# A change to a kernel

A Trainium2 kernel in raw Bass for eight cores. Each change is traced through the code before it is run; then its result is given, and at the end why.

## The inputs

From the reference program:

~~~python
kernel_name = 'mk_seq_postln_d1_jaxref_1024_abcb57'
def setup_inputs(seed: int = 0):
    np.random.seed(seed)
    _w = jnp.asarray
    def _L0_attn_setup():
        import jax, jax.numpy as jnp
        import numpy as np
        NUM_HEADS = 16
        HIDDEN = 1024
        ATTN_DIM = 64
        HEAD_OUT = 64
        OUT_DIM = 1024
        BATCH, SEQ = (2, 2048)
        def _split_heads(y, h):
            b, s, _ = y.shape
            return y.reshape(b, s, h, -1).transpose(0, 2, 1, 3)
        key = jax.random.key(seed)
        ks = jax.random.split(key, 9)
        s_in = 1.0 / np.sqrt(HIDDEN)
        s_o = 1.0 / np.sqrt(NUM_HEADS * HEAD_OUT)
        return {'x': jax.random.normal(ks[0], (BATCH, SEQ, HIDDEN), dtype=jnp.float32), 'Wq': jax.random.uniform(ks[1], (HIDDEN, NUM_HEADS * ATTN_DIM), jnp.float32, -s_in, s_in), 'bq': jax.random.uniform(ks[2], (NUM_HEADS * ATTN_DIM,), jnp.float32, -s_in, s_in), 'Wk': jax.random.uniform(ks[3], (HIDDEN, NUM_HEADS * ATTN_DIM), jnp.float32, -s_in, s_in), 'bk': jax.random.uniform(ks[4], (NUM_HEADS * ATTN_DIM,), jnp.float32, -s_in, s_in), 'Wv': jax.random.uniform(ks[5], (HIDDEN, NUM_HEADS * HEAD_OUT), jnp.float32, -s_in, s_in), 'bv': jax.random.uniform(ks[6], (HIDDEN, NUM_HEADS * HEAD_OUT)[1:], jnp.float32, -s_in, s_in), 'Wo': jax.random.uniform(ks[7], (NUM_HEADS * HEAD_OUT, OUT_DIM), jnp.float32, -s_o, s_o), 'bo': jax.random.uniform(ks[8], (OUT_DIM,), jnp.float32, -s_o, s_o)}
    _L0_attn_in = _L0_attn_setup()
    def _L0_ffn_setup():
        import jax, jax.numpy as jnp
        import numpy as np
        N_EMBD = 1024
        N_STATE = 4096
        key = jax.random.key(seed)
        k_x, k_w1, k_b1, k_w2, k_b2 = jax.random.split(key, 5)
        x = jax.random.normal(k_x, (4, 2048, N_EMBD), dtype=jnp.float32)
        w1 = jax.random.normal(k_w1, (N_EMBD, N_STATE), dtype=jnp.float32) * (1.0 / np.sqrt(N_EMBD))
        b1 = jax.random.normal(k_b1, (N_STATE,), dtype=jnp.float32) * 0.02
        w2 = jax.random.normal(k_w2, (N_STATE, N_EMBD), dtype=jnp.float32) * (1.0 / np.sqrt(N_STATE))
        b2 = jax.random.normal(k_b2, (N_EMBD,), dtype=jnp.float32) * 0.02
        return {'x': x, 'w1': w1, 'b1': b1, 'w2': w2, 'b2': b2}
    _L0_ffn_in = _L0_ffn_setup()
    _d = {
        "L0_attn_x": _L0_attn_in["x"],
        "L0_attn_Wq": _L0_attn_in["Wq"],
        "L0_attn_bq": _L0_attn_in["bq"],
        "L0_attn_Wk": _L0_attn_in["Wk"],
        "L0_attn_bk": _L0_attn_in["bk"],
        "L0_attn_Wv": _L0_attn_in["Wv"],
        "L0_attn_bv": _L0_attn_in["bv"],
        "L0_attn_Wo": _L0_attn_in["Wo"],
        "L0_attn_bo": _L0_attn_in["bo"],
        "L0_ffn_w1": _L0_ffn_in["w1"],
        "L0_ffn_b1": _L0_ffn_in["b1"],
        "L0_ffn_w2": _L0_ffn_in["w2"],
        "L0_ffn_b2": _L0_ffn_in["b2"],
    }
    _x0 = _d["L0_attn_x"]
    _d["L0_attn_x"] = jax.random.normal(jax.random.fold_in(jax.random.key(seed), 1), (8, 4096, 1024), dtype=_x0.dtype)
    del _x0
    return _d
~~~

## The kernel

This version passes the check below. Parts that the changes do not touch are left out, as marked.

~~~python
import numpy as np
from contextlib import ExitStack
import concourse.bass as bass
import concourse.mybir as mybir
from concourse.bass_utils import run_bass_kernel_spmd
F32 = mybir.dt.float32
BF16 = mybir.dt.bfloat16
AF = mybir.ActivationFunctionType
ALU = mybir.AluOpType
AXX = mybir.AxisListType.X
S = 4096
E = 1024
NP = 8
NQ = 8
NHC = 32
NDS = 16
ND = NQ * NP * NDS
NES = 8
NW = 10
NWB = 96
VW = 32 * 192
LAG = 2
EPS = 1e-5
SCALE = 0.125
U_T, U_F1, U_F2, U_END = 64, 80, 336, 592
QUOTA = [4] * 16 + [0, 0] + [4] * 52 + [64, 4, 4, 30] + [4] * 53 + [6]
L_GELU = (70, 73)
START = 4
KG = 7 * 8
NG = 52
G_T, G_F1, G_F2 = 8, 12, 44
CUM = [sum(QUOTA[:i + 1]) for i in range(len(QUOTA))]
def due(u):
    return next(i for i, c in enumerate(CUM) if c >= u)
def group_base(pq):
    return KG + NG * pq
def f2_order():
    seq = [(0, h) for h in range(LAG)]
    for h in range(LAG, NHC):
        seq += [(1, h - LAG), (0, h)]
    return seq + [(1, h) for h in range(NHC - LAG, NHC)]
F2_SEQ = f2_order()
F2_ENDS = (F2_SEQ.index((0, NHC - 1)) + 1, 64)
CHUNKS = [("x", 0), ("q", 0), ("q", 1), ("v", 0), ("v", 1), ("x", 1), ("x", 2), ("x", 3),
          ("k", 0), ("k", 1), ("x", 4), ("x", 5), ("x", 6), ("x", 7)]
ACT_CASTS = {-1: (0, 1, 2), 1: (3,), 4: (4,), 7: (5, 6), 11: (7, 8), 15: (9, 10), 19: (11,),
             23: (12,), 27: (13,)}
DVE_CASTS = {-1: (0, 1, 2, 3, 4), 3: (5, 6), 7: (7,), 11: (8,), 15: (9, 10), 19: (11,),
             23: (12,), 27: (13,)}
def build():
    nc = bass.Bass("TRN2", target_bir_lowering=False)
    def dram_in(name, shape):
        return nc.dram_tensor(name, shape, F32, kind="ExternalInput").ap()
# ... lines 54 to 68 left out
    y_d = nc.dram_tensor("y", [S, E], F32, kind="ExternalOutput").ap()
    def scratch(name, shape):
        return nc.dram_tensor(name, shape, BF16, kind="Internal").ap()
# ... lines 72 to 76 left out
    with ExitStack() as st0:
        def SB(*a):
            return st0.enter_context(nc.sbuf_tensor(*a))
        def PS(*a):
            return st0.enter_context(nc.psum_tensor(*a))
        def sem(name):
            return st0.enter_context(nc.semaphore(name))
        ld_c, ld_id = sem("ld_c"), sem("ld_id")
        ld_st = [sem("ld_st0"), sem("ld_st1")]
        act_cast, dve_cast = sem("act_cast"), sem("dve_cast")
        ld_wo = sem("ld_wo")
        q_out = [sem("q_out0"), sem("q_out1")]
        v_out = [sem("v_out0"), sem("v_out1")]
        k_out = [sem("k_out0"), sem("k_out1")]
        cast_w1, cast_w2 = sem("cast_w1"), sem("cast_w2")
        dve_const, dve_xsum, dve_mean = sem("dve_const"), sem("dve_xsum"), sem("dve_mean")
        pe_q, act_q = sem("pe_q"), sem("act_q")
        pe_v, dve_v = sem("pe_v"), sem("dve_v")
        pe_kap, dve_kap = sem("pe_kap"), sem("dve_kap")
        pe_k0, dve_k0 = sem("pe_k0"), sem("dve_k0")
        ld_k = [sem("ld_k0"), sem("ld_k1")]
        ld_v = [sem("ld_v0"), sem("ld_v1")]
        ld_q = [sem(f"ld_q{i}") for i in range(NP)]
        pe_s, act_exp = sem("pe_s"), sem("act_exp")
        pe_pv, pe_o = sem("pe_pv"), sem("pe_o")
        dve_raw, dve_dd = sem("dve_raw"), sem("dve_dd")
        dve_rc, dve_norm = sem("dve_rc"), sem("dve_norm")
        pe_fill, dve_fill = sem("pe_fill"), sem("dve_fill")
        ld_h = [sem("ld_h0"), sem("ld_h1")]
        gp_bo, gp_b2 = sem("gp_bo"), sem("gp_b2")
        dve_st, dve_agg, act_ln, act_rs = sem("dve_st"), sem("dve_agg"), sem("act_ln"), sem("act_rs")
        dve_h1b, gp_h1, dve_y = sem("dve_h1b"), sem("gp_h1"), sem("dve_y")
        ld_w = [sem(f"ld_w{i}") for i in range(NW)]
        pe_w2, act_gelu = sem("pe_w2"), sem("act_gelu")
        out_y = [sem("out_y0"), sem("out_y1")]
        eps_pp = SB("eps_pp", [128, 1], F32)
        idb = SB("idb", [128, 128], BF16)
        bq_pp = SB("bq_pp", [128, 8], F32)
        bk_pp = SB("bk_pp", [128, 8], F32)
        kap_pp = SB("kap_pp", [128, 8], F32)
        b1_pp = SB("b1_pp", [128, NHC], F32)
        xpart = SB("xpart", [128, NQ * 8], F32)
        xmean = SB("xmean", [128, 8], F32)
# ... lines 120 to 127 left out
        with ExitStack() as stA:
            def SBA(*a):
                return stA.enter_context(nc.sbuf_tensor(*a))
# ... lines 131 to 142 left out
        o_sb = [SB(f"o_sb{i}", [128, S], BF16) for i in range(2)]
        wo_sb = SB("wo_sb", [128, 8 * E], BF16)
        es_sb = [SB(f"es_sb{i}", [128, 1024], BF16) for i in range(NES)]
        v_sb = [SB(f"v_sb{i}", [128, VW], BF16) for i in range(2)]
        h_sb = [[SB(f"h_sb{i}_{t}", [128, E], F32) for t in range(4)] for i in range(2)]
        h1b_sb = [SB(f"h1b_sb{i}", [128, E], BF16) for i in range(2)]
        h1T_sb = SB("h1T_sb", [128, 8 * 512], BF16)
        hT_sb = SB("hT_sb", [128, NHC * 512], BF16)
        w_sb = w_lo + [SB(f"w_sb{i}", [128, 1024], BF16) for i in range(6, NW)]
        ps_s = [PS("ps_s0", [128, 1024], F32), PS("ps_s1", [128, 1024], F32)]
        ps_od = [PS("ps_od0", [128, 512], F32), PS("ps_od1", [128, 512], F32)]
        pf = [PS("pf0", [128, 512], F32), PS("pf1", [128, 512], F32)]
        qbank = [ps_s[i // 2][:, (i % 2) * 512:(i % 2 + 1) * 512] for i in range(4)]
        vbank = [ps_od[0], ps_od[1], pf[0], pf[1]]
        def block_starts(J):
            if J >= 128 + START and (J - START) % 128 == 0:
                return J // 128 - 1
            return None
        def chunk_dst(i, half):
            kind, n = CHUNKS[i]
            dst = {"x": xT, "q": wq_sb, "k": wk_sb, "v": wv_sb}[kind]
            return dst[:, n * 4096 + half * 2048: n * 4096 + half * 2048 + 2048]
        def wait_chunk(e, kind, n):
            i = CHUNKS.index((kind, n))
            e.wait_ge(act_cast, i + 1)
            e.wait_ge(dve_cast, i + 1)
        def pe_stage_a(e):
            for st in range(NQ):
                wait_chunk(e, "x", st)
                if st == 0:
                    wait_chunk(e, "q", 1)
                for fc in range(8):
                    n = st * 8 + fc
                    if n >= 4:
                        e.wait_ge(act_q, n - 3)
                    for cc in range(8):
                        m = e.matmul(qbank[n % 4],
                                     wq_sb[:, cc * E + fc * 128: cc * E + (fc + 1) * 128],
                                     xT[:, (st * 8 + cc) * 512:(st * 8 + cc + 1) * 512],
                                     start=(cc == 0), stop=(cc == 7))
                    m.then_inc(pe_q, 1)
                for j in range(4):
                    for half in range(2):
                        n = st * 8 + j * 2 + half
                        if n == 0:
                            wait_chunk(e, "v", 1)
                        if n >= 4:
                            e.wait_ge(dve_v, n - 3)
                        for cc in range(8):
                            x0 = (st * 8 + cc) * 512 + j * 128
                            m = e.matmul(vbank[n % 4][:], xT[:, x0:x0 + 128],
                                         wv_sb[:, cc * E + half * 512: cc * E + (half + 1) * 512],
                                         start=(cc == 0), stop=(cc == 7))
                        m.then_inc(pe_v, 1)
            wait_chunk(e, "k", 1)
            e.wait_ge(dve_mean, 2)
            e.wait_ge(act_q, 64)
            for fc in range(8):
                for cc in range(8):
                    m = e.matmul(ps_s[0][:, fc:fc + 1],
                                 wk_sb[:, cc * E + fc * 128: cc * E + (fc + 1) * 128],
                                 xmean_b[:, cc:cc + 1], start=(cc == 0), stop=(cc == 7))
            m.then_inc(pe_kap, 1)
            for st in range(NQ):
                if st < 4:
                    e.wait_ge(dve_v, 61 + st)
                else:
                    e.wait_ge(dve_k0, st - 3)
                for cc in range(8):
                    m = e.matmul(vbank[st % 4][:], wk_sb[:, cc * E: cc * E + 128],
                                 xT[:, (st * 8 + cc) * 512:(st * 8 + cc + 1) * 512],
                                 start=(cc == 0), stop=(cc == 7))
                m.then_inc(pe_k0, 1)
            e.wait_ge(dve_kap, 1)
            e.wait_ge(dve_k0, 8)
            e.wait_ge(dve_const, 3)
        def pe_kproj(e, J):
            n = J // 2
            p, st = n // 8 + 1, n % 8
            if J % 2 == 0 and n >= 2:
                e.wait_ge(dve_fill, n - 1)
            for cc in range(4 * (J % 2), 4 * (J % 2) + 4):
                m = e.matmul(pf[n % 2][:],
                             wk_sb[:, cc * E + p * 128: cc * E + (p + 1) * 128],
                             xT[:, (st * 8 + cc) * 512:(st * 8 + cc + 1) * 512],
                             start=(cc == 0), stop=(cc == 7))
            if J % 2:
                m.then_inc(pe_fill, 1)
        def pe_scores(e, g):
            pair, kc = g // 32, g % 32
            qc, p = pair // NP, pair % NP
            if kc == 0:
                if qc:
                    e.wait_ge(ld_k[p % 2], 16 * ((pair - NP) // 2 + 1))
                    e.wait_ge(ld_q[p], 16 * qc)
                elif p:
                    e.wait_ge(dve_fill, 8 * p)
            if g >= 2:
                e.wait_ge(act_exp, g - 1)
            for hh in range(2):
                m = e.matmul(ps_s[g % 2][:, hh * 512:(hh + 1) * 512],
                             k_sb[p % 2][hh * 64:(hh + 1) * 64, kc * 128:(kc + 1) * 128],
                             q_sb[hh * 64:(hh + 1) * 64, p * 512:(p + 1) * 512],
                             start=True, stop=True, tile_position=(hh * 64, 0))
            m.then_inc(pe_s, 1)
        def pe_values(e, j):
            pair, dj = j // NDS, j % NDS
            b = pair % 2
            if j == ND - 1:
                e.wait_ge(act_exp, 2 * ND)
            if dj == 0:
                e.wait_ge(ld_v[b], 16 * (pair // 2 + 1))
            for hh in range(2):
                if dj == 0 and pair:
                    e.wait_ge(dve_raw, 2 * (pair - 1) + hh + 1)
                for g in (2 * j, 2 * j + 1):
                    kc = g % 32
                    v0 = kc * 192 + hh * 64
                    m = e.matmul(ps_od[hh][:], v_sb[b][:, v0:v0 + 128],
                                 es_sb[g % NES][:, hh * 512:(hh + 1) * 512],
                                 start=(kc == 0), stop=(kc == 31))
                if hh == 0 and dj == NDS - 1:
                    m.then_inc(pe_o, 1)
            m.then_inc(pe_pv, 1)
        def pe_bank(e, n):
            e.wait_ge(dve_fill, n - 1)
        def pe_post(e, pq):
            base = group_base(pq)
            l = 0
            for tt in range(4):
                for half in range(2):
                    gi = tt * 2 + half
                    for cc in range(8):
                        while l < due(gi * 8 + cc + 1):
                            yield
                            l += 1
                        if cc == 0:
                            pe_bank(e, base + gi)
                        if gi == 0 and cc == 0:
                            e.wait_ge(ld_wo, 16)
                            e.wait_ge(dve_norm, 2 * NP * (pq + 1))
                        m = e.matmul(pf[gi % 2][:],
                                     o_sb[pq % 2][:, cc * 512 + tt * 128: cc * 512 + (tt + 1) * 128],
                                     wo_sb[:, cc * E + half * 512: cc * E + (half + 1) * 512],
                                     start=(cc == 0), stop=(cc == 7))
                    m.then_inc(pe_fill, 1)
            for tt in range(4):
                gi = G_T + tt
                while l < due(U_T + 4 * tt + 4):
                    yield
                    l += 1
                pe_bank(e, base + gi)
                e.wait_ge(dve_h1b, 4 * pq + tt + 1)
                if pq == 0 and tt == 0:
                    e.wait_ge(ld_id, 16)
                tb = pf[gi % 2][:].bitcast(BF16)
                for cc in range(8):
                    m = e.transpose(tb[:, cc * 128:(cc + 1) * 128],
                                    h1b_sb[tt % 2][:, cc * 128:(cc + 1) * 128], idb[:])
                m.then_inc(pe_fill, 1)
            for hc in range(NHC):
                gi = G_F1 + hc
                n = NWB * pq + hc
                for cc in range(8):
                    while l < due(U_F1 + hc * 8 + cc + 1):
                        yield
                        l += 1
                    if cc == 0:
                        pe_bank(e, base + gi)
                        e.wait_ge(ld_w[n % NW], 16 * (n // NW + 1))
                        if hc == 0:
                            e.wait_ge(dve_fill, base + G_F1)
                    m = e.matmul(pf[gi % 2][:], w_sb[n % NW][:, cc * 128:(cc + 1) * 128],
                                 h1T_sb[:, cc * 512:(cc + 1) * 512],
                                 start=(cc == 0), stop=(cc == 7))
                m.then_inc(pe_fill, 1)
            for q4 in range(4):
                tp = q4 // 2
                for i, (ab, hc) in enumerate(F2_SEQ):
                    while l < due(U_F2 + 64 * q4 + i + 1):
                        yield
                        l += 1
                    gi = G_F2 + 2 * q4 + ab
                    n = NWB * pq + NHC + q4 * 16 + hc // 2
                    if hc == 0:
                        pe_bank(e, base + gi)
                    if ab == 0 and hc % 2 == 0:
                        e.wait_ge(ld_w[n % NW], 16 * (n // NW + 1))
                    if q4 == 0 and ab == 0 and hc in (0, 24):
                        e.wait_ge(act_gelu, 2 * pq + 1 + hc // 24)
                    t0 = hc * 512 + (2 * tp + ab) * 128
                    m = e.matmul(pf[gi % 2][:], hT_sb[:, t0:t0 + 128],
                                 w_sb[n % NW][:, (hc % 2) * 512:(hc % 2 + 1) * 512],
                                 start=(hc == 0), stop=(hc == NHC - 1))
                    if hc == NHC - 1:
                        m.then_inc(pe_fill, 1)
                    elif ab == 1 and hc % 2 == 1:
                        m.then_inc(pe_w2, 1)
        def pe_program(e):
            pe_stage_a(e)
            posts = []
            for J in range(ND + 1):
                if J < ND:
                    pe_scores(e, 2 * J)
                    pe_scores(e, 2 * J + 1)
                if J:
                    pe_values(e, J - 1)
                if J < 2 * KG:
                    pe_kproj(e, J)
                pq = block_starts(J)
                if pq is not None:
                    posts.append(pe_post(e, pq))
                for post in posts:
                    next(post, None)
            for post in posts + [pe_post(e, NQ - 1)]:
                for _ in post:
                    pass
        def act_casts(e, n):
            for i in ACT_CASTS.get(n, ()):
                e.wait_ge(ld_st[i % 2], 16 * (i // 2 + 1))
                e.activation(chunk_dst(i, 0), xst[i % 2][:, 0:2048], AF.Copy).then_inc(act_cast, 1)
        def act_stage_a(e):
            act_casts(e, -1)
            e.wait_ge(ld_c, 16 * 6)
            for st in range(NQ):
                if st >= 3:
                    e.wait_ge(q_out[st % 2], 16 * ((st - 1) // 2))
                for fc in range(8):
# ... lines 371 to 375 left out
                    act_casts(e, n)
        def act_exps(e, g):
            if g == 0:
                e.wait_ge(v_out[0], 64)
                e.wait_ge(v_out[1], 64)
            if g >= NES:
                e.wait_ge(pe_pv, (g - NES) // 2 + 1)
            e.wait_ge(pe_s, g + 1)
            e.activation(es_sb[g % NES][:], ps_s[g % 2][:], AF.Exp,
                         scale=SCALE).then_inc(act_exp, 1)
        def act_rstd(e, pq, which, tp):
            n = 4 * pq + 2 * which + tp
            c = which * 4 + tp * 2
            e.wait_ge(dve_agg, 2 * (n + 1))
            e.activation(lnv_sb[:, c:c + 2], bass.AP(mv_sb, 2 * c + 1, [[16, 128], [2, 2]]),
                         AF.Ln, bias=eps_pp[:, 0:1]).then_inc(act_ln, 1)
            e.wait_ge(act_ln, n + 1)
            e.activation(rs_sb[:, c:c + 2], lnv_sb[:, c:c + 2], AF.Exp,
                         scale=-0.5).then_inc(act_rs, 1)
        def act_post(e, pq):
            base = group_base(pq)
            l = 0
            for tp in range(2):
                while l < due(32 * (tp + 1)) + 2:
                    yield
                    l += 1
                act_rstd(e, pq, 0, tp)
            while l < L_GELU[0]:
                yield
                l += 1
            e.wait_ge(dve_fill, base + G_F1 + 24)
            e.activation(hT_sb[:, 0:24 * 512], hT_sb[:, 0:24 * 512], AF.Gelu).then_inc(act_gelu, 1)
            while l < L_GELU[1]:
                yield
                l += 1
            e.wait_ge(dve_fill, base + G_F1 + 32)
            e.activation(hT_sb[:, 24 * 512:], hT_sb[:, 24 * 512:], AF.Gelu).then_inc(act_gelu, 1)
            for tp in range(2):
                while l < due(U_F2 + 128 * (tp + 1)) + 2:
                    yield
                    l += 1
                act_rstd(e, pq, 1, tp)
        def act_program(e):
            act_stage_a(e)
            posts = []
            for J in range(ND + 1):
                if J < ND:
                    act_exps(e, 2 * J)
                    act_exps(e, 2 * J + 1)
                pq = block_starts(J)
                if pq is not None:
                    posts.append(act_post(e, pq))
                for post in posts:
                    next(post, None)
            for post in posts + [act_post(e, NQ - 1)]:
                for _ in post:
                    pass
        def dve_casts(e, n):
            for i in DVE_CASTS.get(n, ()):
                e.wait_ge(ld_st[i % 2], 16 * (i // 2 + 1))
                e.tensor_copy(chunk_dst(i, 1), xst[i % 2][:, 2048:4096]).then_inc(dve_cast, 1)
        def dve_sums(e, st):
            wait_chunk(e, "x", st)
            e.reduce_sum(xpart[:, st * 8:(st + 1) * 8],
                         bass.AP(xT, st * 4096, [[NQ * 4096, 128], [512, 8], [1, 512]]),
                         axis=AXX).then_inc(dve_xsum, 1)
            if st == NQ - 1:
                e.wait_ge(dve_xsum, NQ)
                e.reduce_sum(xmean[:], bass.AP(xpart, 0, [[NQ * 8, 128], [1, 8], [8, NQ]]),
                             axis=AXX).then_inc(dve_mean, 1)
                e.wait_ge(dve_mean, 1)
                e.tensor_scalar(xmean_b[:], xmean[:], 1.0 / S, None,
                                ALU.mult).then_inc(dve_mean, 1)
        def dve_stage_a(e):
# ... lines 450 to 473 left out
            for st in range(NQ):
                e.wait_ge(pe_k0, st + 1)
                e.tensor_scalar(k_sb[0][:, st * 512:(st + 1) * 512], vbank[st % 4][:],
                                bk_pp[:, 0:1], kap_pp[:, 0:1],
                                ALU.add, ALU.subtract).then_inc(dve_k0, 1)
        def dve_kproj(e, n):
            p, st = n // 8 + 1, n % 8
            if p >= 2 and st == 0:
                e.wait_ge(k_out[p % 2], 16 * (p // 2))
            e.wait_ge(pe_fill, n + 1)
            e.tensor_scalar(k_sb[p % 2][:, st * 512:(st + 1) * 512], pf[n % 2][:],
                            bk_pp[:, p:p + 1], kap_pp[:, p:p + 1],
                            ALU.add, ALU.subtract).then_inc(dve_fill, 1)
        def dve_normalize(e, J):
            pair, dj = J // NDS - 1, J % NDS
            if pair < 0 or dj > 2:
                return
            qc, p = pair // NP, pair % NP
            if dj == 0:
                if pair:
                    e.wait_ge(dve_norm, 2 * pair)
                e.wait_ge(pe_o, pair + 1)
                e.tensor_copy(raw_sb[0][:], ps_od[0][:]).then_inc(dve_raw, 1)
                e.wait_ge(pe_pv, NDS * (pair + 1))
                e.tensor_copy(raw_sb[1][:], ps_od[1][:]).then_inc(dve_raw, 1)
                return
            if dj == 1:
                e.wait_ge(dve_raw, 2 * pair + 2)
                e.tensor_copy(dd_sb[0:64, :], raw_sb[0][64:128, :]).then_inc(dve_dd, 1)
                e.tensor_copy(dd_sb[64:128, :], raw_sb[1][0:64, :]).then_inc(dve_dd, 1)
            half = slice((dj - 1) * 256, dj * 256)
            e.wait_ge(dve_dd, 2 * pair + 2)
            e.reciprocal(dd_sb[:, half], dd_sb[:, half]).then_inc(dve_rc, 1)
            if dj == 2:
                if qc >= 2 and p == 0:
                    e.wait_ge(pe_fill, group_base(qc - 2) + G_T)
                e.wait_ge(dve_rc, 2 * (pair + 1))
                for hh in range(2):
                    rows = slice(64 * hh, 64 * hh + 64)
                    e.tensor_tensor(o_sb[qc % 2][rows, p * 512:(p + 1) * 512], raw_sb[hh][rows, :],
                                    dd_sb[rows, :], ALU.mult).then_inc(dve_norm, 1)
        def dve_stats(e, pq, which, tt, half):
            h = h_sb[pq % 2][tt]
            n = 16 * pq + 8 * which + 2 * tt + half
            c = which * 4 + tt
            e.bn_stats(st_sb[:, tt * 12 + half * 6: tt * 12 + half * 6 + 6],
                       h[:, half * 512:(half + 1) * 512]).then_inc(dve_st, 1)
            return n, c
        def dve_mean_var(e, pq, which, tt):
            c = which * 4 + tt
            e.bn_aggr(mv_sb[:, 2 * c:2 * c + 2], st_sb[:, tt * 12:(tt + 1) * 12]).then_inc(dve_agg, 1)
        def dve_apply(e, pq, which, tt):
            c = which * 4 + tt
            h = h_sb[pq % 2][tt]
            e.wait_ge(act_rs, 4 * pq + 2 * which + tt // 2 + 1)
            if which == 0 and tt >= 2:
                e.wait_ge(pe_fill, group_base(pq) + G_T + tt - 1)
            dst, signal = (h, dve_y) if which else (h1b_sb[tt % 2], dve_h1b)
            e.tensor_scalar(dst[:], h[:], mv_sb[:, 2 * c:2 * c + 1], rs_sb[:, c:c + 1],
                            ALU.subtract, ALU.mult).then_inc(signal, 1)
        def dve_transposed(e, pq, tt):
            gi = G_T + tt
            n = group_base(pq) + gi
            e.wait_ge(pe_fill, n + 1)
            e.tensor_copy(bass.AP(h1T_sb, tt * 128, [[4096, 128], [512, 8], [1, 128]]),
                          pf[gi % 2][:].bitcast(BF16).rearrange("p (c t) -> p c t", c=8),
                          ).then_inc(dve_fill, 1)
        def dve_post(e, pq):
# ... lines 542 to 545 left out
            for tt in range(4):
                for half in range(2):
                    gi = 2 * tt + half
                    cols = slice(half * 512, (half + 1) * 512)
                    while l < due(8 * gi + 8):
                        yield
                        l += 1
                    e.wait_ge(pe_fill, base + gi + 1)
                    e.wait_ge(gp_bo, 4 * pq + tt + 1)
                    e.tensor_tensor(h[tt][:, cols], pf[gi % 2][:], h[tt][:, cols],
                                    ALU.add).then_inc(dve_fill, 1)
                    e.wait_ge(dve_fill, base + gi + 1)
                    dve_stats(e, pq, 0, tt, half)
                nst += 2
# ... lines 560 to 573 left out
            for hc in range(NHC):
                gi = G_F1 + hc
                while l < due(U_F1 + 8 * hc + 8):
                    yield
                    l += 1
                e.wait_ge(pe_fill, base + gi + 1)
                e.tensor_scalar(hT_sb[:, hc * 512:(hc + 1) * 512], pf[gi % 2][:],
                                b1_pp[:, hc:hc + 1], None, ALU.add).then_inc(dve_fill, 1)
            for q4 in range(4):
                tp, half = q4 // 2, q4 % 2
                cols = slice(half * 512, (half + 1) * 512)
                for ab in range(2):
                    tt = 2 * tp + ab
                    gi = G_F2 + 2 * q4 + ab
                    while l < due(U_F2 + 64 * q4 + F2_ENDS[ab]):
                        yield
                        l += 1
                    e.wait_ge(pe_fill, base + gi + 1)
                    e.wait_ge(gp_b2, 4 * pq + tt + 1)
                    e.tensor_tensor(h[tt][:, cols], pf[gi % 2][:], h[tt][:, cols],
                                    ALU.add).then_inc(dve_fill, 1)
                    e.wait_ge(dve_fill, base + gi + 1)
                    dve_stats(e, pq, 1, tt, half)
                    nst += 1
                    if half:
                        e.wait_ge(dve_st, nst)
                        dve_mean_var(e, pq, 1, tt)
                if half:
                    for ab in range(2):
                        while l < due(U_F2 + 64 * q4 + 64) + 3 + ab:
                            yield
                            l += 1
                        dve_apply(e, pq, 1, 2 * tp + ab)
        def dve_program(e):
            dve_stage_a(e)
            posts = []
            for J in range(ND + 3):
                dve_normalize(e, J)
                if J < 2 * KG and J % 2:
                    dve_kproj(e, J // 2)
                pq = block_starts(J)
                if pq is not None:
                    posts.append(dve_post(e, pq))
                for post in posts:
                    next(post, None)
            for post in posts + [dve_post(e, NQ - 1)]:
                for _ in post:
                    pass
        def sp_stage_a(e):
            for i, (kind, n) in enumerate(CHUNKS):
# ... lines 624 to 626 left out
                if kind == "x":
                    src = xt_d[n * 128:(n + 1) * 128, :]
                else:
                    w = {"q": wq_d, "k": wk_d, "v": wv_d}[kind]
                    src = bass.AP(w.tensor, n * 512 * E, [[E, 128], [128 * E, 4], [1, E]])
# ... lines 632 to 634 left out
        def sp_constants(e):
            for src, dst in ((bq_d, bq_pp), (bk_d, bk_pp), (b1_d, b1_pp)):
                e.dma_start(dst[:], src).then_inc(ld_c, 16)
            for src, dst in ((bv_d, bv_bc), (bo_d, bo_bc), (b2_d, b2_bc)):
                e.dma_start(dst[:], bass.AP(src.tensor, 0, [[0, 128], [1, E]])).then_inc(ld_c, 16)
        def sp_load_v(e, pair):
            b = pair % 2
            if pair == 0:
                e.wait_ge(v_out[0], 64)
                e.wait_ge(v_out[1], 64)
                e.wait_ge(q_out[0], 16 * 3)
                e.wait_ge(q_out[1], 16 * 4)
            p = pair % NP
            e.dma_start(v_sb[b][:], v_d[p * 128:(p + 1) * 128, :]).then_inc(ld_v[b], 16)
        def sp_attention(e, J):
            pair = J // NDS
            qc, p = pair // NP, pair % NP
            if J % NDS == 0:
                if pair:
                    e.wait_ge(pe_pv, NDS * pair)
                if qc == 0:
                    if p:
                        e.wait_ge(dve_fill, 8 * p)
                    else:
                        e.wait_ge(dve_k0, 8)
                    e.dma_start(k_d[p * 128:(p + 1) * 128, :], k_sb[p % 2][:]).then_inc(k_out[p % 2], 16)
                if pair + 1 < NQ * NP:
                    sp_load_v(e, pair + 1)
                    p1 = (pair + 1) % NP
                    if pair + 1 >= NP:
                        e.wait_ge(k_out[p1 % 2], 16 * (p1 // 2 + 1))
                        e.dma_start(k_sb[p1 % 2][:], k_d[p1 * 128:(p1 + 1) * 128, :]).then_inc(ld_k[p1 % 2], 16)
                if 1 <= pair and (pair - 1) // NP + 1 < NQ:
                    qn, p0 = (pair - 1) // NP + 1, (pair - 1) % NP
                    e.dma_start(q_sb[:, p0 * 512:(p0 + 1) * 512],
                                q_d[qn * 128:(qn + 1) * 128, p0 * 512:(p0 + 1) * 512],
                                ).then_inc(ld_q[p0], 16)
            if J % 128 == 113:
                if qc == 0:
                    e.wait_ge(pe_fill, KG)
                if qc >= 2:
                    e.wait_ge(out_y[qc % 2], 64 * (qc // 2))
                for tt in range(4):
                    t0 = qc * 512 + tt * 128
                    e.dma_start(h_sb[qc % 2][tt][:], x_d[t0:t0 + 128, :]).then_inc(ld_h[qc % 2], 16)
        def sp_post(e, pq):
            l = 0
            for tt in range(4):
                while l < due(U_F2 + 128 * (tt // 2 + 1)) + 4 + tt % 2:
                    yield
                    l += 1
                e.wait_ge(dve_y, 4 * pq + tt + 1)
                t0 = pq * 512 + tt * 128
                e.dma_start(y_d[t0:t0 + 128, :], h_sb[pq % 2][tt][:]).then_inc(out_y[pq % 2], 16)
        def sp_program(e):
            sp_stage_a(e)
            sp_load_v(e, 0)
            posts = []
            for J in range(ND + 1):
                if J < ND:
                    sp_attention(e, J)
                pq = block_starts(J)
                if pq is not None:
                    posts.append(sp_post(e, pq))
                for post in posts:
                    next(post, None)
            for post in posts + [sp_post(e, NQ - 1)]:
                for _ in post:
                    pass
            e.wait_ge(out_y[0], 64 * 4)
            e.wait_ge(out_y[1], 64 * 4)
        def gp_stage_a(e):
            e.dma_start(idb[:], id_d).then_inc(ld_id, 16)
            for st in range(NQ):
                if st:
                    e.wait_ge(act_q, 8 * (st + 1))
# ... lines 711 to 718 left out
            e.dma_start(bass.AP(wo_sb, 0, [[8 * E, 128], [E, 8], [1, E]]),
                        bass.AP(wo_d.tensor, 0, [[E, 128], [128 * E, 8], [1, E]]),
                        ).then_inc(ld_wo, 16)
        def gp_cast(e, i):
            src, dst, signal = (w1_d, w1s_d, cast_w1) if i < 16 else (w2_d, w2s_d, cast_w2)
            r0 = (i % 16) * 256
            e.dma_start(dst[r0:r0 + 256, :], src[r0:r0 + 256, :]).then_inc(signal, 16)
        def gp_load_w(e, n):
            if n >= NW:
                pq, c = (n - NW) // NWB, (n - NW) % NWB
                q4, i = (c - NHC) // 16, (c - NHC) % 16
                if c < NHC:
                    e.wait_ge(pe_fill, group_base(pq) + G_F1 + c + 1)
                elif i == 15:
                    e.wait_ge(pe_fill, group_base(pq) + G_F2 + 2 * q4 + 2)
                else:
                    e.wait_ge(pe_w2, 15 * (4 * pq + q4) + i + 1)
            c = n % NWB
            if c < NHC:
                src = w1s_d[c * 128:(c + 1) * 128, :]
            else:
                row = (((c - NHC) // 16) % 2) * 16 + (c - NHC) % 16
                src = w2s_d[row * 128:(row + 1) * 128, :]
            e.dma_start(w_sb[n % NW][:], src).then_inc(ld_w[n % NW], 16)
        def load_due(c):
            if c < NW:
                return 0
            c -= NW
            if c < NHC:
                return due(U_F1 + 8 * c + 8)
            q4, i = (c - NHC) // 16, (c - NHC) % 16
            return due(U_F2 + 64 * q4 + F2_SEQ.index((1, 2 * i + 1)) + 1)
        def gp_add_bo(e, pq, tt):
            e.wait_ge(ld_h[pq % 2], 64 * (pq // 2 + 1))
            h = h_sb[pq % 2][tt]
            e.tensor_tensor(h[:], h[:], bo_bc[:], ALU.add).then_inc(gp_bo, 1)
        def gp_residual(e, pq, tt):
            h = h_sb[pq % 2][tt]
            n = 4 * pq + tt + 1
            e.wait_ge(dve_h1b, n)
            e.tensor_scalar(h[:], h[:], mv_sb[:, 2 * tt:2 * tt + 1], rs_sb[:, tt:tt + 1],
                            ALU.subtract, ALU.mult).then_inc(gp_h1, 1)
            e.wait_ge(gp_h1, n)
            e.tensor_tensor(h[:], h[:], b2_bc[:], ALU.add).then_inc(gp_b2, 1)
        def gp_post(e, pq):
            loads = 0
            for l in range(len(QUOTA)):
                while loads < NWB and load_due(loads) <= l:
                    gp_load_w(e, NWB * pq + loads)
                    loads += 1
                for tt in range(4):
                    if l == due(U_F1) + 1 + 2 * tt:
                        gp_residual(e, pq, tt)
                yield
        def gp_program(e):
            gp_stage_a(e)
            e.wait_ge(ld_c, 16 * 6)
            posts = []
            for J in range(ND + 1):
                if J < 96 and J % 3 == 0:
                    gp_cast(e, J // 3)
                    e.wait_ge(pe_pv, J + 1)
                if J == 120:
                    e.wait_ge(cast_w1, 16 * 16)
                    e.wait_ge(cast_w2, 16 * 16)
                if J < ND and 121 <= J % 128 <= 124:
                    gp_add_bo(e, J // 128, J % 128 - 121)
                pq = block_starts(J)
                if pq is not None:
                    posts.append(gp_post(e, pq))
                for post in posts:
                    next(post, None)
            for post in posts + [gp_post(e, NQ - 1)]:
                for _ in post:
                    pass
        with nc.Block() as block:
            @block.tensor
            def _(eng):
                pe_program(eng)
            @block.scalar
            def _(eng):
                act_program(eng)
            @block.vector
            def _(eng):
                dve_program(eng)
            @block.sync
            def _(eng):
                sp_program(eng)
            @block.gpsimd
            def _(eng):
                gp_program(eng)
    return nc
_ID = np.eye(128, dtype=np.float32)
# ... lines 812 to 833 left out
~~~

## The check

Each version is built for the chip and then run in the instruction-level simulator with its race detector on. The run must end, and the outputs must be finite and agree with the reference within bounds. A version can fail by a data race, a semaphore race, a deadlock, NaN or inf, wrong values, a read of memory that it has not written, or a refusal by the build. The simulator fills memory that was never written with NaN and refuses most reads of bytes that still belong to an earlier tile. The race detector takes semaphore waits and drains, with what follows from them, as order. Queue order serves between TensorE's matmuls and transposes, except in the row-tile case below; on another engine it does not order a compute instruction's write after an earlier compute instruction's read, whatever the distance. It also counts as data races, when nothing orders them, two engines on one PSUM bank and 32-partition quadrant, reads included; two matmuls from different row tiles of one tiling mode into one bank and quadrant; and two Pool instructions in which different Q7 cores both read or both write the same 16 partitions, the cores being counted from each operand's start partition. A wait on an engine's compute instruction covers its earlier compute instructions. Most reads of SBUF or PSUM bytes last written under another tensor's name are refused, padding included.

## Change 1, to the kernel above

~~~diff
--- before.py
+++ after.py
@@ -19,19 +19,32 @@
 NW = 10
 NWB = 96
 VW = 32 * 192
-LAG = 2
+LAG = 4
 EPS = 1e-5
 SCALE = 0.125
 U_T, U_F1, U_F2, U_END = 64, 80, 336, 592
-QUOTA = [4] * 16 + [0, 0] + [4] * 52 + [64, 4, 4, 30] + [4] * 53 + [6]
+QUOTA = [4] * 16 + [0, 0] + [4] * 52 + [64, 4, 4, 32] + [4] * 54
 L_GELU = (70, 73)
 START = 4
 KG = 7 * 8
 NG = 52
 G_T, G_F1, G_F2 = 8, 12, 44
 CUM = [sum(QUOTA[:i + 1]) for i in range(len(QUOTA))]
+ROWS = {"lo": slice(0, 64), "hi": slice(64, 128), "all": slice(0, 128)}
 def due(u):
     return next(i for i, c in enumerate(CUM) if c >= u)
+def slot(u):
+    l = due(u)
+    return 4 * l + min(u - 1 - (CUM[l - 1] if l else 0), 3)
+def split(J):
+    if J >= ND or J % NDS == 0:
+        return False
+    if J < 2 * KG:
+        return True
+    if J < 128 + START:
+        return False
+    l = (J - START) % 128
+    return QUOTA[l] == 4 and not U_T < CUM[l] <= U_F1
 def group_base(pq):
     return KG + NG * pq
 def f2_order():
@@ -98,7 +111,7 @@
         ld_v = [sem("ld_v0"), sem("ld_v1")]
         ld_q = [sem(f"ld_q{i}") for i in range(NP)]
         pe_s, act_exp = sem("pe_s"), sem("act_exp")
-        pe_pv, pe_o = sem("pe_pv"), sem("pe_o")
+        pe_pv, pe_o, pe_lo = sem("pe_pv"), sem("pe_o"), sem("pe_lo")
         dve_raw, dve_dd = sem("dve_raw"), sem("dve_dd")
         dve_rc, dve_norm = sem("dve_rc"), sem("dve_norm")
         pe_fill, dve_fill = sem("pe_fill"), sem("dve_fill")
@@ -216,17 +229,30 @@
             e.wait_ge(dve_kap, 1)
             e.wait_ge(dve_k0, 8)
             e.wait_ge(dve_const, 3)
-        def pe_kproj(e, J):
+        def pe_part(J, part):
+            if split(J):
+                return part
+            return "all" if part == "lo" else None
+        def pe_mm(e, out, lhsT, rhs, part, start, stop):
+            r = ROWS[part]
+            if part == "all":
+                return e.matmul(out, lhsT, rhs, start=start, stop=stop)
+            return e.matmul(out, lhsT[r, :], rhs[r, :], start=start and part == "hi",
+                            stop=stop and part == "lo", tile_position=(r.start, 0))
+        def pe_kproj(e, J, part, i):
+            part = pe_part(J, part)
+            if part is None:
+                return
             n = J // 2
             p, st = n // 8 + 1, n % 8
-            if J % 2 == 0 and n >= 2:
+            cc = 4 * (J % 2) + i
+            if cc == 0 and n >= 2 and part != "lo":
                 e.wait_ge(dve_fill, n - 1)
-            for cc in range(4 * (J % 2), 4 * (J % 2) + 4):
-                m = e.matmul(pf[n % 2][:],
-                             wk_sb[:, cc * E + p * 128: cc * E + (p + 1) * 128],
-                             xT[:, (st * 8 + cc) * 512:(st * 8 + cc + 1) * 512],
-                             start=(cc == 0), stop=(cc == 7))
-            if J % 2:
+            m = pe_mm(e, pf[n % 2][:],
+                      wk_sb[:, cc * E + p * 128: cc * E + (p + 1) * 128],
+                      xT[:, (st * 8 + cc) * 512:(st * 8 + cc + 1) * 512],
+                      part, cc == 0, cc == 7)
+            if cc == 7 and part != "hi":
                 m.then_inc(pe_fill, 1)
         def pe_scores(e, g):
             pair, kc = g // 32, g % 32
@@ -245,52 +271,68 @@
                              q_sb[hh * 64:(hh + 1) * 64, p * 512:(p + 1) * 512],
                              start=True, stop=True, tile_position=(hh * 64, 0))
             m.then_inc(pe_s, 1)
-        def pe_values(e, j):
+        def pe_values(e, j, part, i):
             pair, dj = j // NDS, j % NDS
             b = pair % 2
-            if j == ND - 1:
-                e.wait_ge(act_exp, 2 * ND)
-            if dj == 0:
-                e.wait_ge(ld_v[b], 16 * (pair // 2 + 1))
-            for hh in range(2):
-                if dj == 0 and pair:
+            hh, g = i // 2, 2 * j + i % 2
+            kc = g % 32
+            if part != "hi":
+                if j == ND - 1 and i == 0:
+                    e.wait_ge(act_exp, 2 * ND)
+                if dj == 0 and i == 0:
+                    e.wait_ge(ld_v[b], 16 * (pair // 2 + 1))
+                if dj == 0 and pair and i % 2 == 0:
                     e.wait_ge(dve_raw, 2 * (pair - 1) + hh + 1)
-                for g in (2 * j, 2 * j + 1):
-                    kc = g % 32
-                    v0 = kc * 192 + hh * 64
-                    m = e.matmul(ps_od[hh][:], v_sb[b][:, v0:v0 + 128],
-                                 es_sb[g % NES][:, hh * 512:(hh + 1) * 512],
-                                 start=(kc == 0), stop=(kc == 31))
-                if hh == 0 and dj == NDS - 1:
-                    m.then_inc(pe_o, 1)
-            m.then_inc(pe_pv, 1)
+            v0 = kc * 192 + hh * 64
+            r = ROWS[part]
+            vals = v_sb[b][r, v0:v0 + 128]
+            probs = es_sb[g % NES][r, hh * 512:(hh + 1) * 512]
+            if part == "all":
+                m = e.matmul(ps_od[hh][:], vals, probs, start=(kc == 0), stop=(kc == 31))
+            else:
+                m = e.matmul(ps_od[hh][:], vals, probs, start=(kc == 0 and part == "lo"),
+                             stop=(kc == 31 and part == "hi"), tile_position=(r.start, 0))
+            if part == "lo":
+                if i == 3:
+                    m.then_inc(pe_lo, 1)
+            elif i == 3:
+                m.then_inc(pe_pv, 1)
+            elif i == 1 and dj == NDS - 1:
+                m.then_inc(pe_o, 1)
         def pe_bank(e, n):
             e.wait_ge(dve_fill, n - 1)
-        def pe_post(e, pq):
+        def pe_post(e, pq, which):
             base = group_base(pq)
-            l = 0
+            k = 0
             for tt in range(4):
                 for half in range(2):
                     gi = tt * 2 + half
                     for cc in range(8):
-                        while l < due(gi * 8 + cc + 1):
+                        u = gi * 8 + cc + 1
+                        while k < slot(u):
                             yield
-                            l += 1
-                        if cc == 0:
+                            k += 1
+                        part = pe_part(128 * (pq + 1) + START + due(u), which)
+                        if part is None:
+                            continue
+                        if part != "lo" and cc == 0:
                             pe_bank(e, base + gi)
-                        if gi == 0 and cc == 0:
-                            e.wait_ge(ld_wo, 16)
-                            e.wait_ge(dve_norm, 2 * NP * (pq + 1))
-                        m = e.matmul(pf[gi % 2][:],
-                                     o_sb[pq % 2][:, cc * 512 + tt * 128: cc * 512 + (tt + 1) * 128],
-                                     wo_sb[:, cc * E + half * 512: cc * E + (half + 1) * 512],
-                                     start=(cc == 0), stop=(cc == 7))
-                    m.then_inc(pe_fill, 1)
+                            if gi == 0:
+                                e.wait_ge(ld_wo, 16)
+                                e.wait_ge(dve_norm, 2 * NP * (pq + 1))
+                        m = pe_mm(e, pf[gi % 2][:],
+                                  o_sb[pq % 2][:, cc * 512 + tt * 128: cc * 512 + (tt + 1) * 128],
+                                  wo_sb[:, cc * E + half * 512: cc * E + (half + 1) * 512],
+                                  part, cc == 0, cc == 7)
+                        if part != "hi" and cc == 7:
+                            m.then_inc(pe_fill, 1)
             for tt in range(4):
                 gi = G_T + tt
-                while l < due(U_T + 4 * tt + 4):
+                while k < slot(U_T + 4 * tt + 4):
                     yield
-                    l += 1
+                    k += 1
+                if which == "hi":
+                    continue
                 pe_bank(e, base + gi)
                 e.wait_ge(dve_h1b, 4 * pq + tt + 1)
                 if pq == 0 and tt == 0:
@@ -304,57 +346,83 @@
                 gi = G_F1 + hc
                 n = NWB * pq + hc
                 for cc in range(8):
-                    while l < due(U_F1 + hc * 8 + cc + 1):
+                    u = U_F1 + hc * 8 + cc + 1
+                    while k < slot(u):
                         yield
-                        l += 1
-                    if cc == 0:
+                        k += 1
+                    part = pe_part(128 * (pq + 1) + START + due(u), which)
+                    if part is None:
+                        continue
+                    if part != "lo" and cc == 0:
                         pe_bank(e, base + gi)
                         e.wait_ge(ld_w[n % NW], 16 * (n // NW + 1))
                         if hc == 0:
                             e.wait_ge(dve_fill, base + G_F1)
-                    m = e.matmul(pf[gi % 2][:], w_sb[n % NW][:, cc * 128:(cc + 1) * 128],
-                                 h1T_sb[:, cc * 512:(cc + 1) * 512],
-                                 start=(cc == 0), stop=(cc == 7))
-                m.then_inc(pe_fill, 1)
+                    m = pe_mm(e, pf[gi % 2][:], w_sb[n % NW][:, cc * 128:(cc + 1) * 128],
+                              h1T_sb[:, cc * 512:(cc + 1) * 512], part, cc == 0, cc == 7)
+                    if part != "hi" and cc == 7:
+                        m.then_inc(pe_fill, 1)
             for q4 in range(4):
                 tp = q4 // 2
                 for i, (ab, hc) in enumerate(F2_SEQ):
-                    while l < due(U_F2 + 64 * q4 + i + 1):
+                    u = U_F2 + 64 * q4 + i + 1
+                    while k < slot(u):
                         yield
-                        l += 1
+                        k += 1
+                    part = pe_part(128 * (pq + 1) + START + due(u), which)
+                    if part is None:
+                        continue
                     gi = G_F2 + 2 * q4 + ab
                     n = NWB * pq + NHC + q4 * 16 + hc // 2
-                    if hc == 0:
-                        pe_bank(e, base + gi)
-                    if ab == 0 and hc % 2 == 0:
-                        e.wait_ge(ld_w[n % NW], 16 * (n // NW + 1))
-                    if q4 == 0 and ab == 0 and hc in (0, 24):
-                        e.wait_ge(act_gelu, 2 * pq + 1 + hc // 24)
+                    if part != "lo":
+                        if hc == 0:
+                            pe_bank(e, base + gi)
+                        if ab == 0 and hc % 2 == 0:
+                            e.wait_ge(ld_w[n % NW], 16 * (n // NW + 1))
+                        if q4 == 0 and ab == 0 and hc in (0, 24):
+                            e.wait_ge(act_gelu, 2 * pq + 1 + hc // 24)
                     t0 = hc * 512 + (2 * tp + ab) * 128
-                    m = e.matmul(pf[gi % 2][:], hT_sb[:, t0:t0 + 128],
-                                 w_sb[n % NW][:, (hc % 2) * 512:(hc % 2 + 1) * 512],
-                                 start=(hc == 0), stop=(hc == NHC - 1))
-                    if hc == NHC - 1:
-                        m.then_inc(pe_fill, 1)
-                    elif ab == 1 and hc % 2 == 1:
-                        m.then_inc(pe_w2, 1)
+                    m = pe_mm(e, pf[gi % 2][:], hT_sb[:, t0:t0 + 128],
+                              w_sb[n % NW][:, (hc % 2) * 512:(hc % 2 + 1) * 512],
+                              part, hc == 0, hc == NHC - 1)
+                    if part != "hi":
+                        if hc == NHC - 1:
+                            m.then_inc(pe_fill, 1)
+                        elif ab == 1 and hc % 2 == 1:
+                            m.then_inc(pe_w2, 1)
         def pe_program(e):
             pe_stage_a(e)
-            posts = []
+            first, second = [], []
             for J in range(ND + 1):
                 if J < ND:
                     pe_scores(e, 2 * J)
+                if J >= 2 and split(J - 1):
+                    e.wait_ge(pe_lo, sum(split(j) for j in range(1, J)))
+                pq = block_starts(J - 1)
+                if pq is not None:
+                    second.append(pe_post(e, pq, "lo"))
+                for i in range(4):
+                    if 1 <= J <= 2 * KG:
+                        pe_kproj(e, J - 1, "lo", i)
+                    for post in second:
+                        next(post, None)
+                    if J >= 2 and split(J - 1):
+                        pe_values(e, J - 2, "hi", i)
+                if J < ND:
                     pe_scores(e, 2 * J + 1)
-                if J:
-                    pe_values(e, J - 1)
-                if J < 2 * KG:
-                    pe_kproj(e, J)
+                if J >= 2 and split(J - 1) and split(J):
+                    e.wait_ge(pe_pv, J - 1)
                 pq = block_starts(J)
                 if pq is not None:
-                    posts.append(pe_post(e, pq))
-                for post in posts:
-                    next(post, None)
-            for post in posts + [pe_post(e, NQ - 1)]:
+                    first.append(pe_post(e, pq, "hi"))
+                for i in range(4):
+                    if J < 2 * KG:
+                        pe_kproj(e, J, "hi", i)
+                    for post in first:
+                        next(post, None)
+                    if J:
+                        pe_values(e, J - 1, "lo" if split(J) else "all", i)
+            for post in second + [pe_post(e, NQ - 1, "lo")]:
                 for _ in post:
                     pass
         def act_casts(e, n):
@@ -421,12 +489,13 @@
             for J in range(ND + 1):
                 if J < ND:
                     act_exps(e, 2 * J)
-                    act_exps(e, 2 * J + 1)
-                pq = block_starts(J)
+                pq = block_starts(J - 1)
                 if pq is not None:
                     posts.append(act_post(e, pq))
                 for post in posts:
                     next(post, None)
+                if J < ND:
+                    act_exps(e, 2 * J + 1)
             for post in posts + [act_post(e, NQ - 1)]:
                 for _ in post:
                     pass
@@ -609,9 +678,9 @@
             posts = []
             for J in range(ND + 3):
                 dve_normalize(e, J)
-                if J < 2 * KG and J % 2:
-                    dve_kproj(e, J // 2)
-                pq = block_starts(J)
+                if 2 <= J <= 2 * KG and J % 2 == 0:
+                    dve_kproj(e, J // 2 - 1)
+                pq = block_starts(J - 1)
                 if pq is not None:
                     posts.append(dve_post(e, pq))
                 for post in posts:
@@ -693,7 +762,7 @@
             for J in range(ND + 1):
                 if J < ND:
                     sp_attention(e, J)
-                pq = block_starts(J)
+                pq = block_starts(J - 1)
                 if pq is not None:
                     posts.append(sp_post(e, pq))
                 for post in posts:
@@ -783,7 +852,7 @@
                     e.wait_ge(cast_w2, 16 * 16)
                 if J < ND and 121 <= J % 128 <= 124:
                     gp_add_bo(e, J // 128, J % 128 - 121)
-                pq = block_starts(J)
+                pq = block_starts(J - 1)
                 if pq is not None:
                     posts.append(gp_post(e, pq))
                 for post in posts:
~~~

### Trace

1. Hunks in order.
   - Constants: `LAG` 2→4. The `QUOTA` tail becomes `32] + [4] * 54`. `ROWS`, `slot` and `split` are new.
   - Semaphore `pe_lo` is new.
   - `pe_part`, `pe_mm`: a matmul is cut into rows 64–127 ("hi") and 0–63 ("lo"), both into one bank.
   - `pe_kproj`, `pe_post`: called per unit and per part, touching `pf`, `pe_fill`, `pe_w2`.
   - `pe_values`: per unit and part, touching `ps_od`, `pe_pv`, `pe_o`, `pe_lo`.
   - `pe_program`: new order, scores(2J), lo pass of the fills of J-1 with values hi of J-2, scores(2J+1), hi pass of J with values of J-1.
   - ACT, DVE, SP and Pool: posts start one J later. `dve_kproj` runs at even J, for group `J // 2 - 1`.

2. QUOTA: 16·4=64, then 0,0, then 52·4 gives 272, +64 = 336, +4+4 = 344, +32 = 376, +54·4 = 592. The length is 16+2+52+4+54 = 128. Both equal the old totals, so `U_END` is still reached on line 127. All section bounds (64, 80, 336) fall on line ends.

3. LAG=4: (0,31) stands at index 59, so `F2_ENDS[0]` = 60. `(1, 2i+1)` still follows `(0, 2i+1)`, so a `w_sb` slot is freed by the later reader. `load_due` takes its place from the same `F2_SEQ`. `pe_w2` still gets 15 counts per q4, now from lo or all parts, which come after the hi reads. No conflict.

4. Is a hi matmul ordered against a lo matmul into the same bank? TensorE queue order does not serve across row tiles.
   - hi of J, then lo at J+1: `e.wait_ge(pe_lo, sum(split(j) for j in range(1, J)))`. `pe_lo` rises on unit i=3 of values lo, the last instruction of the hi pass, so it covers the hi fills and the lo values before it.
   - J=2: sum over j=1 is 1, met by step 1's values(0,"lo"). J=16: sum over 1..15 is 15, met by steps 1..15.
   - lo fills and hi values of step J, then hi fills and lo values later in J: `e.wait_ge(pe_pv, J - 1)` when both are split. Values hi of j=J-2, i=3, closes the lo pass and brings `pe_pv` to J-1. Covered.

5. Where J-1 is not split and J is, that wait is skipped. In F2 at l=76, say, lo fills of J-2 run in step J-1's first half and hi fills of J run in step J's second half, into the same two banks. scores(2J-1) is issued after those lo fills and raises `pe_s`. exp(2J-1) waits on it. scores(2J+1) then has `e.wait_ge(act_exp, g - 1)` with g-1 = 2J, before the hi fills. That chain orders them.

6. Accumulation flags. Fills: `start and part == "hi"`, and hi comes first. Values: `start=(kc == 0 and part == "lo")`, and lo comes first there. For j=0 the order is lo kc 0 (start), lo kc 1, then hi kc 0 and hi kc 1 adding. dj=15 falls on J%16==0, which is not split, so `pe_o` and the closing matmul come from "all". `tile_position=(r.start, 0)` is (0,0) or (64,0), matching the operand rows. Sums are whole.

7. es_sb reuse: `pe_pv` reaches j+1 only after values hi of j or "all" of j, so exp's `(g - NES) // 2 + 1` still covers both halves. values lo of j=J-1 needs `act_exp` 2J, which scores(2J+1) has just waited for. Holds.

8. K projection by hand. J=0: `pe_part(0,"hi")` is None as 0%16==0. At J=1 the lo pass runs it as "all", cc 0..3 of group 0. J=1: hi cc 4..7; lo at J=2, where `if cc == 7 and part != "hi"` raises `pe_fill` to 1. DVE at J=2: `dve_kproj(e, 0)` waits `pe_fill` 1 and raises `dve_fill` to 1. In general group n (J=2n, 2n+1) raises `pe_fill` to n+1 in the lo pass of step 2n+2. The waits at cc==0 (`dve_fill` ≥ n-1) are met: group 2 at J=4 needs 1.

9. Question: do the readers of the projected K still wait for something already issued? `pe_scores` has, at kc==0 and qc==0, `elif p:` `e.wait_ge(dve_fill, 8 * p)`. For p=1, g=32, so it is `pe_scores(e, 2 * J)` of J=16, and it waits `dve_fill` ≥ 8.
   - Eight counts need groups 0..7 drained. Group 7 is J=14 and J=15.
   - J=15 is split (15%16≠0, 15<112), so step 15's hi pass issues only rows 64–127 of its cc 4..7, without an increment.
   - Its lo pass is `pe_kproj(e, J - 1, "lo", i)` at J=16.
   - In the loop body, `pe_scores(e, 2 * J)` stands first. The lo loop comes after it on the same in-order queue.

10. Values when PE reaches scores(32): `pe_fill` = 7 (groups 0..6, the last at step 14). `dve_fill` can reach 7. DVE at J=16 sits at `e.wait_ge(pe_fill, n + 1)` with n=7, needing 8. PE waits for `dve_fill` 8, DVE for `pe_fill` 8, and the eighth increment lies behind PE's own wait. Nothing printed raises either semaphore elsewhere before the first post. Lines of `dve_stage_a` are left out, but the numbering (`n - 1` in `pe_kproj`, `group_base` = 56 + 52·pq) counts both semaphores from zero. In the earlier version `pe_kproj(e, 15)` was issued whole in step 15, ahead of scores(32).

11. Does something fail sooner, in steps 0..15? Row-tile pairs there are ordered by step 4. `pf` drains are ordered by `pe_fill`. `ps_od` has one open pair. The Pool casts wait `pe_pv` J+1 with J at most 15, and `pe_pv` reaches 15 at step 16's lo pass, so Pool merely waits as well. SP at J=16 also waits `dve_fill` 8. No earlier race shows.

12. Forecast: the row-tile ordering and the accumulation hold, but the lo pass was moved behind the first score of the next pair, and that score waits for this very pass. The stop is certain on every schedule, at J=16, p=1. The forecast is a deadlock between TensorE and VectorE.

Verdict before the run: it deadlocks (chance of passing: 3 in 100).

### Result

The version deadlocked.

~~~text
DeadlockException: Deadlock detected!
simulate(): machine quiescent with 5 timeline(s) still parked — deadlock:
  Core 0: PE waits for DVE, DVE waits for PE.
  Core 0: PE is stuck at I-1718 (EventSemaphore, just before kernel.py:269): dve_fill (Sem148) is 7 and must be >= 8. DVE I-33996 (TensorScalarPtr, kernel.py:553) would add 1, but comes 5 instructions after I-33991, where DVE is stuck; 464 more instructions would add to it.
  Core 0: DVE is stuck at I-33991 (EventSemaphore, just before kernel.py:565): pe_o (Sem141) is 0 and must be >= 1. PE I-1735 (Matmult, kernel.py:291) would add 1, but comes 17 instructions after I-1718, where PE is stuck; 63 more instructions would add to it.
  Core 0: SP is stuck at I-36602 (EventSemaphore, just before kernel.py:729): pe_pv (Sem140) is 14 and must be >= 16. PE I-1730 (Matmult, kernel.py:293) would add 1, but comes 12 instructions after I-1718, where PE is stuck; 1009 more instructions would add to it.
  Core 0: ACT is stuck at I-27555 (EventSemaphore, just before kernel.py:452): pe_s (Sem138) is 32 and must be >= 33. PE I-1721 (Matmult, kernel.py:269) would add 1, but comes 3 instructions after I-1718, where PE is stuck; 2015 more instructions would add to it.
  Core 0: PL is stuck at I-37061 (EventSemaphore, just before kernel.py:794): pe_pv (Sem140) is 14 and must be >= 16. PE I-1730 (Matmult, kernel.py:293) would add 1, but comes 12 instructions after I-1718, where PE is stuck; 1009 more instructions would add to it.
~~~

## Trying a fix

Steps 9 and 10 found PE's half: dve_fill is 7, needs 8. DVE, however, stops sooner, at pe_o >= 1 in dve_normalize(16), 5 instructions ahead of its eighth increment. The lo pass must precede scores(2J) at projection boundaries, and dve_kproj must precede dve_normalize; either alone still deadlocks.

~~~diff
--- before.py
+++ after.py
@@ -395,5 +395,6 @@
             first, second = [], []
             for J in range(ND + 1):
-                if J < ND:
+                late = J <= 2 * KG and J % NDS == 0
+                if J < ND and not late:
                     pe_scores(e, 2 * J)
                 if J >= 2 and split(J - 1):
@@ -410,4 +411,6 @@
                         pe_values(e, J - 2, "hi", i)
                 if J < ND:
+                    if late:
+                        pe_scores(e, 2 * J)
                     pe_scores(e, 2 * J + 1)
                 if J >= 2 and split(J - 1) and split(J):
@@ -678,7 +681,7 @@
             posts = []
             for J in range(ND + 3):
-                dve_normalize(e, J)
                 if 2 <= J <= 2 * KG and J % 2 == 0:
                     dve_kproj(e, J // 2 - 1)
+                dve_normalize(e, J)
                 pq = block_starts(J - 1)
                 if pq is not None:
~~~

At J = 16 to 112 in steps of 16, the lo pass raises pe_fill to 8p, DVE drains that group before asking for pe_o, and scores(2J) then finds dve_fill at 8p. The lo pass needs nothing from exp(2J), and scores(2J+1) still follows it, so the ordering through act_exp stays. The main risk is a second fault in the post blocks, which the failed run never reached; the waits traced there are reachable. Chance of passing: 77 in 100.

The patched version passed the check.

The run confirms that both moves together let the program end with right values; neither was run alone, and the patched version was not run on a chip. The patch cures the fault. It gives up one overlap: in the seven steps J = 16 to 112, the first score follows the lo pass. "The lo pass must precede scores(2J)" is too strong: issuing cc 4..7 whole in step 15's hi pass would serve too, with the DVE move kept.

## Why change 1 failed

The rule is in the code and the message: each engine works its own program in order, so a wait must not stand ahead of work on which its count depends, directly or through another engine. In the kernel before the change, group 7 was issued in steps 14 and 15 and drained at J=15, before both waits. The Trainium skill's page on hangs names unsatisfiable waits as a cause, so a chip would hang too (not run).

The trace in hindsight. Step 9 decided it, and it holds.

Step 10 is false in "DVE at J=16 sits at `e.wait_ge(pe_fill, n + 1)`": DVE stops before that, in `dve_normalize`. The `pe_fill` cycle is real but would be met second.

Step 11 is false in "SP at J=16 also waits `dve_fill` 8". SP stops earlier, at `e.wait_ge(pe_pv, NDS * pair)`, 14 against 16.

The patched version bears out the row-tile ordering of steps 4 and 5 in the simulator only. Step 10 rested lightly on the unseen lines of `dve_stage_a`.

To carry over. When work is delayed by one iteration across in-order engine programs, find each kind of iteration where a consumer waits for it and check, on the producer and on the draining engine, every wait that now stands in front of the increment, here `dve_normalize` as well as the next pair's score.
